# A change to a kernel

A Trainium2 kernel in raw Bass. Each change is traced through the code before it is run; then its result is given, and at the end why.

## The inputs

From the reference program:

~~~python
kernel_name = 'mk_adj_ffn_d2_adj_r2_53ece6'
~~~

The reference program's inputs, by name, type and shape:

~~~text
x: float32 [128, 64, 128]
adj: float32 [128, 64, 64]
L0_gnn_fc_w: float32 [128, 1024]
L0_gnn_fc_b: float32 [1024]
L0_gnn_q_w: float32 [128, 1]
L0_gnn_q_b: float32 [1]
L0_gnn_k_w: float32 [128, 1]
L0_gnn_k_b: float32 [1]
L0_gnn_fp_w: float32 [1024, 128]
L0_gnn_fp_b: float32 [128]
L0_ffn_route_id: int32 [64]
L0_ffn_Wi: float32 [256, 128]
L0_ffn_bi: float32 [256]
L0_ffn_Wr: float32 [2, 16, 256, 256]
L0_ffn_br: float32 [2, 16, 256]
L0_ffn_Ws: float32 [2, 1, 256, 256]
L0_ffn_bs: float32 [2, 1, 256]
L0_ffn_Wo: float32 [128, 256]
L0_ffn_bo: float32 [128]
L1_gnn_W: float32 [128, 128]
L1_gnn_b: float32 [128]
L1_ffn_W_gat: float32 [128, 16]
L1_ffn_att_src: float32 [4, 4]
L1_ffn_att_dst: float32 [4, 4]
L1_ffn_b_gat: float32 [16]
L1_ffn_ln_gamma: float32 [16]
L1_ffn_ln_beta: float32 [16]
L1_ffn_W1: float32 [4, 128, 256]
L1_ffn_b1: float32 [4, 256]
L1_ffn_W2: float32 [4, 256, 128]
L1_ffn_b2: float32 [4, 128]
L1_ffn_edge_index: int32 [2, 524288]
~~~

## The kernel

This version passes the check below. Parts that the changes do not touch are left out, as marked.

~~~python
from contextlib import ExitStack
import concourse.bass as bass
from concourse import mybir
F32 = mybir.dt.float32
BF16 = mybir.dt.bfloat16
I32 = mybir.dt.int32
U32 = mybir.dt.uint32
ALU = mybir.AluOpType
ACT = mybir.ActivationFunctionType
AX = mybir.AxisListType
P = 128
NODES = 8192
HI = NODES // P
EDGES = 524288
EPP = EDGES // P
SEGS = 4
SEG = EPP // SEGS
ROUNDS = 11
SLOTS = 8 * ROUNDS
COLS = SEGS * SLOTS
EPOCHS = -(-SEG // SLOTS)
LIST = EPOCHS * COLS
BATCH = 8
# ... lines 24 to 31 stand in the diff
        def ps(name, shape, dt=F32):
            return ctx.enter_context(nc.psum_tensor("e_" + name, shape, dt))
        def sem(name):
            return ctx.enter_context(nc.semaphore("e_" + name))
        src = sb("src", [P, SEG], I32)
        dst = sb("dst", [P, SEG], I32)
# ... lines 38 to 40 left out
        lo = sb("lo", [P, EPP], BF16)
        hi = sb("hi", [P, EPP], BF16)
        tmp = sb("tmp", [P, SEG], I32)
        counts = sb("counts", [P, SEGS])
# ... lines 45 to 51 left out
        iota_i = sb("iota_i", [P, P], I32)
        iota = sb("iota", [P, P], BF16)
        ident = sb("ident", [P, P], BF16)
# ... lines 55 to 62 stand in the diff
        dec2 = sb("dec2", [P, COLS], I32)
# ... lines 64 to 69 stand in the diff
        hi8 = sb("hi8", [P, 2, BATCH], I32)
        lo8b = sb("lo8b", [P, 2, BATCH], BF16)
        hi8b = sb("hi8b", [P, 2, BATCH], BF16)
        same = sb("same", [P, 2, BATCH, P], BF16)
        loT = sb("loT", [P, 2, BATCH, P])
        hist = sb("hist", [P, 2, HI])
# ... lines 76 to 82 stand in the diff
        ps_loT = ps("ps_loT", [P, BATCH, P], BF16)
        loaded = [sem(f"loaded{s}") for s in range(SEGS)]
# ... lines 85 to 96 stand in the diff
            @block.sync
            def _(sp):
                for s in range(SEGS):
                    if s:
                        sp.wait_ge(decoded, s)
# ... lines 102 to 110 stand in the diff
                nc.gpsimd.iota(edge_steps[:, :], pattern=[[SLOTS, EPOCHS]], base=0, channel_multiplier=0,
                               allow_small_or_imprecise_dtypes=True).then_inc(consts, 1)
                nc.gpsimd.memset(ident[:, :], 0.0).then_inc(consts, 1)
                nc.gpsimd.memset(ident_hi[:, :], 0.0).then_inc(consts, 1)
                nc.gpsimd.memset(later[:, :], 0.0).then_inc(consts, 1)
# ... lines 116 to 127 left out
            def _(dve):
                def link(ins):
                    steps[0] += 1
                    ins.then_inc(chain, 1)
                    dve.wait_ge(chain, steps[0])
                for s in range(SEGS):
# ... lines 134 to 147 left out
                    link(nc.vector.tensor_scalar(mask[:, :], src[:, :], float(NODES - 1), 256.0, ALU.is_lt, ALU.mult))
                    link(nc.vector.tensor_tensor(hi[:, q], tmp[:, :], mask[:, :], ALU.add))
# ... lines 150 to 165 stand in the diff
                link(nc.vector.tensor_reduce(n_epochs_f[:, :], edge_steps[:, :], AX.X, ALU.add))
# ... lines 167 to 190 stand in the diff
            @block.vector
            def _(dve):
                ne = dve.value_load(n_epochs[0:1, 0:1], min_val=1, max_val=EPOCHS)
# ... lines 194 to 216 left out
                    def link(ins):
                        nonlocal k
                        k += 1
                        ins.then_inc(chain2, 1)
                        dve.wait_ge(chain2, ep * N2 + k)
# ... lines 222 to 236 left out
        rows = sem("rows")
# ... lines 238 to 242 left out
        ranked = sem("ranked")
        rchain = sem("rchain")
        lstored = sem("lstored")
        rstored = sem("rstored")
        topped = sem("topped")
        last_steps = sem("last_steps")
# ... lines 249 to 262 stand in the diff
                nc.gpsimd.partition_all_reduce(top_rank[:, 1:2], top_rank[:, 0:1], P,
                                               bass.bass_isa.ReduceOp.max).then_inc(topped, 1)
            @block.tensor
            def _(pe):
                n = pe.value_load(n_epochs[0:1, 1:2], min_val=1, max_val=EPOCHS * BPE // 2)
                nc.tensor.matmul(ps_hist[:, 0:HI], zeros[:, :], zeros[:, 0:HI], start=True, stop=False,
                                 skip_group_check=True).then_inc(hist_up, 1)
# ... lines 270 to 298 left out
            def _(act):
                act.sem_inc(loT_sb, 1)
                n = act.value_load(n_epochs[0:1, 1:2], min_val=1, max_val=EPOCHS * BPE // 2)
                with act.Fori(0, n) as i:
                    for u in (0, 1):
                        g = 2 * i + u
                        act.wait_ge(loT_ps, g + 1)
                        nc.scalar.copy(loT[:, u], ps_loT[:, :, :]).then_inc(loT_sb, 1)
                        for k in range(BATCH):
                            act.wait_ge(hist_up, g * BATCH + k + 1)
                            nc.scalar.copy(hist[:, k % 2], ps_hist[:, 0:HI]).then_inc(hist_sb, 1)
            @block.vector
            def _(dve):
# ... lines 312 to 321 left out
                    def link(ins):
                        nonlocal k
                        k += 1
                        ins.then_inc(dchain, 1)
                        dve.wait_ge(dchain, i * NC + k)
# ... lines 327 to 340 left out
                    def link(ins):
                        nonlocal k
                        k += 1
                        ins.then_inc(rchain, 1)
                        dve.wait_ge(rchain, i * NR + k)
# ... lines 346 to 355 left out
                with dve.Fori(0, n) as i:
                    onehots(i, 0, 0)
# ... lines 358 to 372 stand in the diff
                dve.sem_inc(topped, 1)
# ... lines 374 to 379 left out
TILES = NODES // P
DIM = 128
HEADS = 8
NB = 64
# ... lines 384 to 390 left out
GH = 4
GE = 4
GAT = GH * GE
ROW = GAT + GH
COLS24 = GAT + 2 * GH
def node_layers(nc, w, x_all, hg_all, xT_dram, table):
    with ExitStack() as ctx:
        def sb(name, shape, dt=F32):
            return ctx.enter_context(nc.sbuf_tensor("n_" + name, shape, dt))
        def ps(name, shape, dt=F32):
            return ctx.enter_context(nc.psum_tensor("n_" + name, shape, dt))
        def sem(name):
            return ctx.enter_context(nc.semaphore("n_" + name))
        M = sb("M", [P, HEADS, DIM])
# ... lines 405 to 416 left out
        ones = sb("ones", [1, P])
# ... lines 418 to 424 left out
        A = [ps_all[u][0] for u in (0, 1)]
        Z = [ps_all[u][1] for u in (0, 1)]
        U = [[ps_all[u][2], ps_all[u][3]] for u in (0, 1)]
        wdram = nc.dram_tensor("n_weff", [EXP0, P, WROW], F32).ap()
        with ExitStack() as tctx:
            def tsb(name, shape, dt=F32):
                return tctx.enter_context(nc.sbuf_tensor("s_" + name, shape, dt))
# ... lines 432 to 437 left out
            small = tsb("small", [1, 2 * DIM])
# ... lines 439 to 447 left out
            consts = tsem("consts")
# ... lines 449 to 515 left out
                    def link(ins):
                        k[0] += 1
                        ins.then_inc(chain, 1)
                        dve.wait_ge(chain, k[0])
# ... lines 520 to 554 left out
                def _(pe):
                    pe.wait_ge(folded, 1)
                    for h in range(HEADS):
                        nc.tensor.matmul(A[h // 4][:, (h % 4) * DIM:(h % 4 + 1) * DIM], fcT[:, h], fp[:, h],
                                         start=True, stop=True)
                        nc.tensor.matmul(Z[0][:, 2 * h:2 * h + 2], fcT[:, h], qk[:, 0:2], start=True, stop=True)
                    for h in range(HEADS):
                        nc.tensor.matmul(Z[1][0:1, 0:DIM], fcb[:, h:h + 1], fp[:, h], start=(h == 0),
                                         stop=(h == HEADS - 1))
                    nc.tensor.matmul(Z[1][0:1, DIM:DIM + HEADS], qk[:, 2:3], fcb[:, :], start=True,
                                     stop=True).then_inc(folded, 1)
# ... lines 566 to 586 left out
        prime = sb("prime", [1, 2, TILES], I32)
        VT = sb("VT", [P, 2, P])
        NCH = 42
        S = {n: sem(n) for n in (
            "dve", "init", "consts2", "ve_ready", "rstd_ready", "f_ready", "tr", "fT_ready", "kq", "q_in_sel", "kd_ready",
            "z_ready", "sub", "exp", "attn", "atT_ps", "atT_sb", "U_ps", "UT0", "UT1", "y", "neg", "sig",
            "H1", "h1r", "L1", "h2r", "L2", "h3r", "fo", "w_ready0", "w_ready1", "L2free", "fd", "V", "Vsb",
            "gnn", "carrier", "hg", "hg_sb", "xT0", "xT1", "stored")}
# ... lines 595 to 598 left out
        with nc.Block() as block:
# ... lines 600 to 648 left out
                    def link(ins):
                        nonlocal cnt
                        cnt += 1
                        ins.then_inc(S["dve"], 1)
                        dve.wait_ge(S["dve"], i * NCH + cnt)
# ... lines 654 to 656 left out
                            dve.sem_inc(S["carrier"], 1)
                            link(nc.vector.bn_stats(stats[:, u], xt))
                            dve.sem_inc(S["carrier"], 1)
# ... lines 660 to 773 left out
            def _(pe):
# ... lines 775 to 777 left out
                with pe.Fori(0, TILES // 2) as i:
# ... lines 779 to 797 left out
                        pe.sem_inc(S["carrier"], 1)
# ... lines 799 to 854 left out
                    tr(2, lambda u: (S["f_ready"], 6 * i + 4 + u + 1))
# ... lines 856 to 870 stand in the diff
        def sem(name):
            return ctx.enter_context(nc.semaphore("m_" + name))
        slots = nc.dram_tensor("m_slots", [CAP, ROW], F32).ap()
        Y = nc.dram_tensor("m_Y", [TILES, P, GE * DIM], F32).ap()
        counts = sb("counts", [P, 4], I32)
        m0 = sb("m0", [P, TILES, GH])
        den = sb("den", [P, TILES, GH])
        num = sb("num", [P, TILES, GAT])
        t4 = sb("t4", [P, TILES, GH])
        t4b = sb("t4b", [P, TILES, GH])
# ... lines 881 to 883 left out
        with nc.Block() as block:
            @block.sync
            def _(sp):
                sp.dma_start(counts[:, :], counts_dram).then_inc(cload, 16)
                sp.wait_ge(cload, 16)
        with ExitStack() as c1:
# ... lines 890 to 899 stand in the diff
            b2 = sb1("b2", [1, GE * DIM])
            ones = sb1("ones", [1, P])
# ... lines 902 to 921 stand in the diff
            mx = sb1("mx", [P, GT, GH])
            m1 = sb1("m1", [P, GT, GH])
            sc = sb1("sc", [P, GT, GH])
            prod = sb1("prod", [P, GT * K * GAT])
# ... lines 926 to 935 stand in the diff
            HALF = "(t p k) c -> p t (k c)"
# ... lines 937 to 946 stand in the diff
                        for g in range(GROUPS):
# ... lines 948 to 953 stand in the diff
                            sp.wait_ge(S["ellfree"], ro * GROUPS + g + 1)
                            sp.dma_start(ell[:, u].rearrange("p (t n) -> p t n", t=GT),
                                         sl[:, g * GT:(g + 1) * GT]).then_inc(els[u], 16)
                        sp.wait_ge(S["ellfree"], ro * GROUPS + GROUPS + 2)
                        sp.sem_inc(S["carrier"], 1)
                @block.gpsimd
                def _(pool):
# ... lines 961 to 992 stand in the diff
                    cnt = [0]
                    def link(ins):
                        cnt[0] += 1
                        ins.then_inc(S["dve"], 1)
                        dve.wait_ge(S["dve"], cnt[0])
                    def bt(ap):
                        return ap.unsqueeze(2).to_broadcast([P, TILES, GH])
# ... lines 1000 to 1006 stand in the diff
                    link(nc.vector.tensor_tensor(zc[:, :, :], adst,
                                                 last[:, GAT:ROW].unsqueeze(1).to_broadcast([P, TILES, GH]), ALU.add))
# ... lines 1009 to 1017 left out
                    dve.sem_inc(S["init"], 1)
# ... lines 1019 to 1021 left out
                    for h in range(GH):
                        q = slice(h * GE, (h + 1) * GE)
                        link(nc.vector.tensor_tensor(num[:, :, q], hg_all[:, :, q], t4[:, :, h:h + 1].to_broadcast([P, TILES, GE]), ALU.mult))
                        link(nc.vector.tensor_tensor(prod[:, 0:TILES * GE].rearrange("p (t e) -> p t e", t=TILES),
                                                     last[:, q].unsqueeze(1).to_broadcast([P, TILES, GE]),
# ... lines 1027 to 1064 stand in the diff
                            gk += 1
                            ins.then_inc(S["dvg"], 1)
                            dve.wait_ge(S["dvg"], ro * NG + gk)
                        for g in range(GROUPS):
# ... lines 1069 to 1093 left out
                            dve.sem_inc(S["ellfree"], 1)
                            link(nc.vector.tensor_reduce(part[:, :, :], prod[:, :].rearrange("p (t k f) -> p t f k", t=GT, k=K),
                                                         AX.X, ALU.add))
# ... lines 1097 to 1108 stand in the diff
                            pe.wait_ge(xls[u], 16 * (i + 1))
                            for c in range(GE * 2):
                                pe.wait_ge(S["gelu"], g * 8 + c + 1)
# ... lines 1112 to 1127 stand in the diff
                                     (w2[:, :, :, :].rearrange("p e c o -> p (e c) o"),
                                      w["W2"].rearrange("e (c p) o -> p (e c) o", p=P)),
# ... lines 1130 to 1144 stand in the diff
                            g = 2 * i + u
                            for c in range(GE * 2):
# ... lines 1147 to 1149 left out
                                nc.scalar.activation(hh[:, c], ps1[c % 4][:, :], ACT.Gelu, bias=b1[:, c:c + 1]).then_inc(S["gelu"], 1)
                            if more:
                                act.dma_start(xg[:, u], xT_dram[:, bass.ds((g + 2) * MG, MG)]).then_inc(xls[u], 16)
# ... lines 1153 to 1166 stand in the diff
                    with act.Fori(0, nr) as ro:
                        for g in range(GROUPS):
                            act.wait_ge(S["ex_in"], ro * GROUPS + g + 1)
                            nc.scalar.activation(sc[:, :, :], sc[:, :, :], ACT.Exp)
                            nc.scalar.activation(zk[:, :], zk[:, :], ACT.Exp).then_inc(S["ex_out"], 1)
        with ExitStack() as c2:
            def sb2(name, shape, dt=F32):
                return c2.enter_context(nc.sbuf_tensor("m2_" + name, shape, dt))
# ... lines 1175 to 1193 left out
            with nc.Block() as block:
                @block.sync
                def _(sp):
                    for dst, src in ((bg, w["b_gat"]), (gam, w["gamma"]), (bet, w["beta"])):
                        sp.dma_start(dst[:, :], src.partition_broadcast(P)).then_inc(S2["ld"], 16)
                    with sp.Fori(0, TILES // NY) as i:
                        for t in range(NY):
                            sp.wait_ge(S2["yfree"], i * NY + t + 1)
                            sp.sem_inc(S2["carrier"], 1)
                            sp.dma_start(yl[:, t], Y[bass.ds(i * NY + t, 1)].squeeze(0)).then_inc(ys[t], 16)
                    for t in range(NY):
                        sp.wait_ge(ys[t], 16 * (TILES // NY))
                @block.gpsimd
                def _(pool):
                    nc.gpsimd.memset(hf[:, :], -0.5).then_inc(S2["pw"], 1)
                    pool.wait_ge(S2["pw"], 2)
                    nc.gpsimd.tensor_tensor(r2[:, :], r1[:, :], hf[:, :], ALU.pow).then_inc(S2["pwd"], 1)
                @block.scalar
                def _(act):
                    act.wait_ge(S2["ex"], 1)
                    nc.scalar.activation(g4[:, :, :], g4[:, :, :], ACT.Exp).then_inc(S2["exd"], 1)
                    with act.Fori(0, TILES // OG) as i:
                        act.wait_ge(S2["comb"], OG * i + OG)
                        act.dma_start(xo[:, bass.ds(i * OG, OG)], x_all[:, bass.ds(i * OG, OG)]).then_inc(S2["stored"], 16)
                    act.wait_ge(S2["stored"], 16 * (TILES // OG))
                @block.vector
                def _(dve):
                    cnt = [0]
                    def link(ins):
                        cnt[0] += 1
                        ins.then_inc(S2["dve"], 1)
                        dve.wait_ge(S2["dve"], cnt[0])
# ... lines 1226 to 1267 left out
                    with dve.Fori(0, TILES // NY) as i:
                        for t in range(NY):
                            dve.wait_ge(ys[t], 16 * (i + 1))
                            xt = x_all[:, bass.ds(i * NY + t, 1), :].squeeze(1)
                            for e in range(GE):
                                gs = g4[:, bass.ds(i * NY + t, 1), e:e + 1].squeeze(1)
                                ins = nc.vector.scalar_tensor_tensor(out=xt, in0=yl[:, t, e * DIM:(e + 1) * DIM], scalar=gs,
# ... lines 1275 to 1279 left out
                            dve.sem_inc(S2["yfree"], 1)
_ARGS = ("x", "adj", "adjT", "fcT", "fp", "fcbT", "q_w", "k_w", "q_b", "k_b", "fp_b", "WiT", "biT", "WoT", "bo", "gWT",
         "gb", "Wgat", "att_src", "att_dst", "route", "WsT", "bsT", "WrT", "brT", "b_gat", "gamma", "beta", "W1", "b1T",
# ... lines 1283 to 1298 stand in the diff
    from concourse.bass_utils import run_bass_kernel_spmd
    g = {k: np.asarray(v) for k, v in inputs.items()}
# ... lines 1301 to 1334 left out
~~~

## The check

Each version is built for the chip and then run in the instruction-level simulator with its race detector on. The run must end, and the outputs must be finite and agree with the reference within bounds. A version can fail by a data race, a semaphore race, a deadlock, NaN or inf, wrong values, a read of memory that it has not written, or a refusal by the build. The simulator fills memory that was never written with NaN and refuses most reads of bytes that still belong to an earlier tile.

## Change 1, to the kernel above

~~~diff
--- before.py
+++ after.py
@@ -24,8 +24,9 @@
 BPE = COLS // BATCH
 HB = 16
 TAG = 0x20000000
+K = 16
 SB = 13
-def sort_edges(nc, edge_index, n_clamped, lists, counts_out):
+def sort_edges(nc, edge_index, hist_keys, lists, counts_out):
     with ExitStack() as ctx:
         def sb(name, shape, dt=F32):
             return ctx.enter_context(nc.sbuf_tensor("e_" + name, shape, dt))
@@ -55,8 +56,8 @@
         ident_hi = sb("ident_hi", [P, P], BF16)
         later = sb("later", [P, P], BF16)
         zeros = sb("zeros", [P, P], BF16)
-        oh_lo = sb("oh_lo", [P, 2, HB, P], BF16)
-        oh_hi = sb("oh_hi", [P, 2, HB, HI], BF16)
+        oh_lo = sb("oh_lo", [P, 2, BATCH, P], BF16)
+        oh_hi = sb("oh_hi", [P, 2, BATCH, HI], BF16)
         picked = sb("picked", [P, COLS])
         picked_i = picked[:, :].bitcast(I32)
         dec = sb("dec", [P, COLS], I32)
@@ -64,6 +65,7 @@
         node_d = sb("node_d", [P, LIST])
         node_s = sb("node_s", [P, LIST], I32)
         rank = sb("rank", [P, LIST])
+        slotf = sb("slotf", [P, LIST])
         d8 = sb("d8", [P, 2, BATCH])
         d8i = sb("d8i", [P, 2, BATCH], I32)
         lo8 = sb("lo8", [P, 2, BATCH], I32)
@@ -76,7 +78,6 @@
         before = sb("before", [P, 2, BATCH])
         inside = sb("inside", [P, 2, BATCH])
         masked = sb("masked", [P, 2, BATCH, HI])
-        clamped = sb("clamped", [P, HI])
         ps_hist = ps("ps_hist", [P, 512])
         ps_row = ps("ps_row", [P, 2, BATCH, P])
         ps_base = ps("ps_base", [P, 2, BATCH, HI])
@@ -85,12 +86,8 @@
         consts = sem("consts")
         decoded = sem("decoded")
         chain = sem("chain")
-        made = sem("onehots_made")
-        free = sem("onehots_free")
-        hdone = sem("clamped_hist_done")
         counted = sem("counted")
         maxed = sem("maxed")
-        ready = sem("epochs_ready")
         stored = sem("stored")
         steps = [0]
         with nc.Block() as block:
@@ -102,9 +99,10 @@
                     e = edge_index.rearrange("two (p e) -> two p e", p=P)
                     sp.dma_start(src[:, :], e[0, :, s * SEG:(s + 1) * SEG]).then_inc(loaded[s], 16)
                     sp.dma_start(dst[:, :], e[1, :, s * SEG:(s + 1) * SEG]).then_inc(loaded[s], 16)
-                sp.wait_ge(ready, 2)
-                sp.dma_start(n_clamped, clamped[:, :]).then_inc(stored, 16)
-                sp.wait_ge(stored, 16)
+                sp.wait_ge(decoded, SEGS)
+                sp.dma_start(hist_keys[0], lo[:, :]).then_inc(stored, 16)
+                sp.dma_start(hist_keys[1], hi[:, :]).then_inc(stored, 16)
+                sp.wait_ge(stored, 32)
             @block.gpsimd
             def _(pool):
                 nc.gpsimd.iota(iota_i[:, :], pattern=[[1, P]], base=0, channel_multiplier=0).then_inc(consts, 1)
@@ -150,16 +148,6 @@
                     dve.sem_inc(decoded, 1)
                 dve.sem_inc(counted, 1)
                 dve.wait_ge(consts, 11)
-                with dve.Fori(0, EPP // HB // 2) as i:
-                    for u in (0, 1):
-                        q = bass.ds((2 * i + u) * HB, HB)
-                        dve.wait_ge(free, 2 * i + u + 1)
-                        nc.vector.tensor_tensor(oh_lo[:, u], lo[:, q].unsqueeze(2).to_broadcast([P, HB, P]),
-                                                iota[:, :].unsqueeze(1).to_broadcast([P, HB, P]),
-                                                ALU.is_equal).then_inc(made, 1)
-                        nc.vector.tensor_tensor(oh_hi[:, u], hi[:, q].unsqueeze(2).to_broadcast([P, HB, HI]),
-                                                iota[:, 0:HI].unsqueeze(1).to_broadcast([P, HB, HI]),
-                                                ALU.is_equal).then_inc(made, 1)
                 dve.wait_ge(maxed, 1)
                 link(nc.vector.tensor_reduce(top[:, :], countmax[:, :], AX.X, ALU.max))
                 link(nc.vector.tensor_scalar(edge_steps[:, :], edge_steps[:, :], top[:, 0:1], None, ALU.is_lt))
@@ -167,24 +155,6 @@
                 link(nc.vector.tensor_scalar(n_epochs_f[:, :], n_epochs_f[:, :], 1.0, None, ALU.max))
                 link(nc.vector.tensor_copy(n_epochs[:, 0:1], n_epochs_f[:, :]))
                 link(nc.vector.tensor_scalar(n_epochs[:, 1:2], n_epochs_f[:, :], float(BPE // 2), None, ALU.mult))
-                dve.sem_inc(ready, 1)
-                dve.wait_ge(hdone, 1)
-                nc.vector.tensor_copy(clamped[:, :], ps_hist[:, 0:HI]).then_inc(ready, 1)
-            @block.tensor
-            def _(pe):
-                pe.sem_inc(free, 2)
-                pe.wait_ge(consts, 11)
-                nc.tensor.matmul(ps_hist[:, 0:HI], zeros[:, :], zeros[:, 0:HI], start=True, stop=False,
-                                 skip_group_check=True)
-                with pe.Fori(0, EPP // HB // 2) as i:
-                    for u in (0, 1):
-                        pe.wait_ge(made, 2 * (2 * i + u + 1))
-                        for k in range(HB):
-                            mm = nc.tensor.matmul(ps_hist[:, 0:HI], oh_lo[:, u, k], oh_hi[:, u, k], start=False,
-                                                  stop=False, skip_group_check=True)
-                        mm.then_inc(free, 1)
-                nc.tensor.matmul(ps_hist[:, 0:HI], zeros[:, :], zeros[:, 0:HI], start=False, stop=True,
-                                 skip_group_check=True).then_inc(hdone, 1)
         carrier = sem("carrier")
         chain2 = sem("chain2")
         with nc.Block() as block:
@@ -249,14 +219,14 @@
         with nc.Block() as block:
             @block.sync
             def _(sp):
-                sp.dma_start(lists[0], node_d[:, :]).then_inc(lstored, 16)
                 sp.dma_start(lists[1], node_s[:, :].bitcast(F32)).then_inc(lstored, 16)
                 sp.wait_ge(ranked, 1)
                 sp.dma_start(lists[2], rank[:, :]).then_inc(rstored, 16)
+                sp.dma_start(lists[0], slotf[:, :]).then_inc(rstored, 16)
                 sp.wait_ge(ranked, 2)
                 sp.dma_start(counts_out, n_epochs[:, :]).then_inc(rstored, 16)
-                sp.wait_ge(lstored, 32)
-                sp.wait_ge(rstored, 32)
+                sp.wait_ge(lstored, 16)
+                sp.wait_ge(rstored, 48)
             @block.gpsimd
             def _(pool):
                 pool.wait_ge(topped, 1)
@@ -358,15 +328,15 @@
                     onehots(i, 1, 1)
                     ranks(i, 0)
                     ranks(i, 1)
-                dve.sem_inc(ranked, 1)
                 valid = node_d
                 seq = [0]
                 def link(ins):
                     seq[0] += 1
                     ins.then_inc(last_steps, 1)
                     dve.wait_ge(last_steps, seq[0])
-                dve.wait_ge(lstored, 32)
-                dve.wait_ge(ranked, 1)
+                link(nc.vector.scalar_tensor_tensor(out=slotf[:, :], in0=node_d[:, :], scalar=float(K), in1=rank[:, :],
+                                                    op0=ALU.mult, op1=ALU.add))
+                dve.sem_inc(ranked, 1)
                 link(nc.vector.tensor_scalar(valid[:, :], node_d[:, :], float(NODES), None, ALU.is_lt))
                 link(nc.vector.tensor_tensor(valid[:, :], valid[:, :], rank[:, :], ALU.mult))
                 link(nc.vector.tensor_reduce(top_rank[:, 0:1], valid[:, :], AX.X, ALU.max))
@@ -856,15 +826,15 @@
                     for u in (0, 1):
                         pe.wait_ge(S["fT_ready"], 6 * i + 4 + u + 1)
                         nc.tensor.matmul(A[u][:, 0:COLS24], fT[:, u], w24[:, :], start=True, stop=True).then_inc(S["hg"], 1)
-K = 16
 CAP = NODES * K
 OUTSIDE = float(4 * CAP)
 EMPTY = -1e30
 GT = 8
 GROUPS = TILES // GT
+NBUF = 4
 MG = 512
 GAT_SLOPE = 0.2
-def edge_and_expert_layers(nc, w, x_all, hg_all, xT_dram, table, n_clamped, lists, counts_dram, out):
+def edge_and_expert_layers(nc, w, x_all, hg_all, xT_dram, table, hist_keys, lists, counts_dram, out):
     with ExitStack() as ctx:
         def sb(name, shape, dt=F32):
             return ctx.enter_context(nc.sbuf_tensor("m_" + name, shape, dt))
@@ -890,10 +860,21 @@
             def sb1(name, shape, dt=F32):
                 return c1.enter_context(nc.sbuf_tensor("m1_" + name, shape, dt))
             ps1 = [c1.enter_context(nc.psum_tensor(f"m1_p{k}", [P, 512], F32)) for k in range(4)]
-            ps2 = [c1.enter_context(nc.psum_tensor(f"m1_q{k}", [P, 512], F32)) for k in range(4)]
-            node_d = sb1("node_d", [P, LIST])
-            node_s = sb1("node_s", [P, LIST])
-            rank = sb1("rank", [P, LIST])
+            ps2 = [c1.enter_context(nc.psum_tensor(f"m1_q{k}", [P, 512], F32)) for k in range(2)]
+            ps_hist = c1.enter_context(nc.psum_tensor("m1_hist", [P, 512], F32))
+            slotf = sb1("slotf", [P, COLS])
+            node_s = sb1("node_s", [P, COLS])
+            rank = sb1("rank", [P, COLS])
+            ok = sb1("ok", [P, COLS])
+            ok2 = sb1("ok2", [P, COLS])
+            slot_i = sb1("slot_i", [P, COLS], I32)
+            lo = sb1("lo", [P, EPP], BF16)
+            hi = sb1("hi", [P, EPP], BF16)
+            bins_i = sb1("bins_i", [P, P, HB], I32)
+            bins = sb1("bins", [P, P, HB], BF16)
+            oh_lo = sb1("oh_lo", [P, 2, P, HB], BF16)
+            oh_hi = sb1("oh_hi", [P, 2, HI, HB], BF16)
+            zeros = sb1("zeros", [P, P], BF16)
             w1 = sb1("w1", [P, GE, HID])
             b1 = sb1("b1", [P, GE * 2])
             w2 = sb1("w2", [P, GE, 2, DIM])
@@ -902,20 +883,15 @@
             xg = sb1("xg", [P, 2, MG])
             hh = sb1("hh", [P, GE * 2, MG])
             yb = sb1("yb", [P, 4, GE * DIM])
-            prime = sb1("prime", [1, 6, 4], I32)
+            prime = sb1("prime", [1, 4 + NBUF, 4], I32)
             fill = sb1("fill", [P, K, ROW])
             nclamp = sb1("nclamp", [P, TILES])
             last = sb1("last", [P, ROW])
             has = sb1("has", [P, TILES])
-            rel = sb1("rel", [P, 2, 8])
-            in1 = sb1("in1", [P, 2, 8])
-            ok = sb1("ok", [P, 2, 8])
-            big = sb1("big", [P, 2, 8])
-            slot = sb1("slot", [P, 2, 8])
-            round0 = sb1("round0", [P, 1])
-            src8 = sb1("src8", [P, 2, 8], I32)
-            slot8 = sb1("slot8", [P, 2, 8], I32)
-            rows = sb1("rows", [P, 2, 8, ROW])
+            round_lo = sb1("round_lo", [P, 1])
+            src8 = sb1("src8", [P, NBUF, 8], I32)
+            slot8 = sb1("slot8", [P, NBUF, 8], I32)
+            rows = sb1("rows", [P, NBUF, 8, ROW])
             ell = sb1("ell", [P, 2, GT * K * ROW])
             zk = sb1("zk", [P, GT * K * GH])
             zl = sb1("zl", [P, GT * K * GH])
@@ -926,10 +902,10 @@
             part = sb1("part", [P, GT, GAT])
             S = {n: c1.enter_context(nc.semaphore("m1_" + n)) for n in (
                 "wl", "small", "consts", "xl0", "xl1", "xfree", "l1", "gelu", "l2", "ysb", "yst0", "yst1", "yst2", "yst3",
-                "filled", "idx", "idx_dma", "gat0", "gat1", "sca0", "sca1", "scattered", "ell0", "ell1", "ellfree", "round_done",
+                "filled", "keys", "lists", "lists_free", "pool", "pidx", "gat0", "gat1", "gat2", "gat3", "sca0", "sca1", "sca2", "sca3", "scattered", "made", "free", "hist", "ell0", "ell1", "ellfree", "round_done",
                 "dve", "dvc", "dvg", "carrier", "ex_in", "ex_out", "init", "epochs")}
-            gat = [S["gat0"], S["gat1"]]
-            sca = [S["sca0"], S["sca1"]]
+            gat = [S[f"gat{u}"] for u in range(NBUF)]
+            sca = [S[f"sca{u}"] for u in range(NBUF)]
             els = [S["ell0"], S["ell1"]]
             xls = [S["xl0"], S["xl1"]]
             yst = [S[f"yst{t}"] for t in range(4)]
@@ -937,10 +913,11 @@
             with nc.Block() as block:
                 @block.sync
                 def _(sp):
-                    for dst, src in ((node_d[:, :], lists[0]), (node_s[:, :], lists[1]), (rank[:, :], lists[2]),
-                                     (nclamp[:, :], n_clamped), (last[:, :], table[NODES - 1].partition_broadcast(P))):
-                        sp.dma_start(dst, src).then_inc(S["small"], 16)
+                    for dst, src in ((lo[:, :], hist_keys[0]), (hi[:, :], hist_keys[1])):
+                        sp.dma_start(dst, src).then_inc(S["keys"], 16)
+                    sp.dma_start(last[:, :], table[NODES - 1].partition_broadcast(P)).then_inc(S["small"], 16)
                     nr = sp.value_load(counts[0:1, 2:3], min_val=1, max_val=EDGES // K)
+                    ne = sp.value_load(counts[0:1, 0:1], min_val=1, max_val=EPOCHS)
                     sp.wait_ge(S["consts"], 3)
                     sl = slots.rearrange(HALF, p=P, k=K)
                     with sp.Fori(0, nr) as ro:
@@ -948,6 +925,11 @@
                             sp.dma_start(sl[:, g * GT:(g + 1) * GT],
                                          fill[:, :, :].rearrange("p k c -> p (k c)").unsqueeze(1).to_broadcast([P, GT, K * ROW])
                                          ).then_inc(S["filled"], 16)
+                        with sp.Fori(0, ne) as ep:
+                            sp.wait_ge(S["lists_free"], ro * ne + ep + 1)
+                            sp.sem_inc(S["carrier"], 1)
+                            for dst, src in ((slotf, lists[0]), (node_s, lists[1]), (rank, lists[2])):
+                                sp.dma_start(dst[:, :], src[:, bass.ds(ep * COLS, COLS)]).then_inc(S["lists"], 16)
                         sp.wait_ge(S["scattered"], ro + 1)
                         for g in range(GROUPS):
                             u = g % 2
@@ -961,32 +943,82 @@
                     nc.gpsimd.memset(ones[:, :], 1.0).then_inc(S["consts"], 1)
                     nc.gpsimd.memset(fill[:, :, 0:GAT], 0.0).then_inc(S["consts"], 1)
                     nc.gpsimd.memset(fill[:, :, GAT:ROW], EMPTY).then_inc(S["consts"], 1)
+                    nc.gpsimd.memset(zeros[:, :], 0.0).then_inc(S["consts"], 1)
+                    nc.gpsimd.iota(bins_i[:, :, :], pattern=[[1, P], [0, HB]], base=0,
+                                   channel_multiplier=0).then_inc(S["consts"], 1)
+                    nc.gpsimd.memset(round_lo[:, :], 0.0).then_inc(S["consts"], 1)
+                    pool.sem_inc(S["lists_free"], 1)
                     nr = pool.value_load(counts[0:1, 2:3], min_val=1, max_val=EDGES // K)
-                    nit = pool.value_load(counts[0:1, 1:2], min_val=1, max_val=LIST // 16)
-                    for u in (0, 1):
-                        pool.dma_start(prime[:, u], counts_dram[0:1, :]).then_inc(sca[u], 16)
+                    ne = pool.value_load(counts[0:1, 0:1], min_val=1, max_val=EPOCHS)
+                    IT = COLS // 8 // NBUF
+                    NPE = 9
+                    NPR = 1
+                    first = sca[0].num
+                    def gathers(u):
+                        for k in range(8):
+                            nc.gpsimd.indirect_dma_start(
+                                out=rows[:, u, k], out_offset=None, in_=table,
+                                in_offset=bass.IndirectOffsetOnAxis(ap=src8[:, u, k:k + 1].bitcast(U32), axis=0)
+                            ).then_inc(gat[u], 16)
+                    def scatters(u):
+                        for k in range(8):
+                            nc.gpsimd.indirect_dma_start(
+                                out=slots, out_offset=bass.IndirectOffsetOnAxis(ap=slot8[:, u, k:k + 1].bitcast(U32), axis=0),
+                                in_=rows[:, u, k], in_offset=None, bounds_check=CAP - 1, oob_is_err=False
+                            ).then_inc(sca[u], 16)
+                    pool.wait_ge(S["consts"], 6)
                     with pool.Fori(0, nr) as ro:
-                        pool.wait_ge(S["filled"], (ro + 1) * 16 * GROUPS)
-                        with pool.Fori(ro * nit, ro * nit + nit) as it:
-                            for u in (0, 1):
-                                pool.wait_ge(S["idx"], 2 * it + u + 1)
-                                pool.wait_ge(sca[u], 128 * it + 16)
+                        with pool.Fori(0, ne) as ep:
+                            q = ro * ne + ep
+                            k = 0
+                            def link(ins):
+                                nonlocal k
+                                k += 1
+                                ins.then_inc(S["pool"], 1)
+                                pool.wait_ge(S["pool"], q * NPE + ro + k)
                                 pool.sem_inc(S["carrier"], 1)
-                                for k in range(8):
-                                    nc.gpsimd.indirect_dma_start(
-                                        out=rows[:, u, k], out_offset=None, in_=table,
-                                        in_offset=bass.IndirectOffsetOnAxis(ap=src8[:, u, k:k + 1].bitcast(U32), axis=0)
-                                    ).then_inc(gat[u], 16)
-                            for u in (0, 1):
-                                pool.wait_ge(gat[u], 128 * it + 128)
+                            for u in range(NBUF):
+                                pool.dma_start(prime[:, u], counts_dram[0:1, :]).then_inc(sca[u], 16)
+                            pool.wait_ge(S["lists"], 48 * (q + 1))
+                            pool.sem_inc(S["carrier"], 1)
+                            g_ts, g_tt = nc.gpsimd.tensor_scalar, nc.gpsimd.tensor_tensor
+                            link(g_ts(rank[:, :], rank[:, :], round_lo[:, 0:1], None, ALU.subtract))
+                            link(g_ts(ok[:, :], rank[:, :], 0.0, None, ALU.is_ge))
+                            link(g_ts(ok2[:, :], rank[:, :], float(K), None, ALU.is_lt))
+                            link(g_tt(ok[:, :], ok[:, :], ok2[:, :], ALU.mult))
+                            link(g_ts(slotf[:, :], slotf[:, :], round_lo[:, 0:1], None, ALU.subtract))
+                            link(g_tt(slotf[:, :], slotf[:, :], ok[:, :], ALU.mult))
+                            link(g_ts(ok[:, :], ok[:, :], -OUTSIDE, OUTSIDE, ALU.mult, ALU.add))
+                            link(g_tt(slotf[:, :], slotf[:, :], ok[:, :], ALU.add))
+                            link(nc.gpsimd.tensor_copy(slot_i[:, :], slotf[:, :]))
+                            assert k == NPE
+                            pool.wait_ge(S["filled"], (ro + 1) * 16 * GROUPS)
+                            pool.sem_inc(S["carrier"], 1)
+                            with pool.Fori(0, IT) as it:
+                                for u in range(NBUF):
+                                    pool.wait_ge(sca[u], 128 * it + 16)
+                                    pool.sem_inc(S["carrier"], 1)
+                                    c8 = bass.ds((it * NBUF + u) * 8, 8)
+                                    nc.gpsimd.tensor_copy(src8[:, u], node_s[:, c8].bitcast(I32)).then_inc(S["pidx"], 1)
+                                    nc.gpsimd.tensor_copy(slot8[:, u], slot_i[:, c8]).then_inc(S["pidx"], 1)
+                                    pool.wait_ge(S["pidx"], (q * IT + it) * 2 * NBUF + 2 * u + 2)
+                                    pool.sem_inc(S["carrier"], 1)
+                                    gathers(u)
+                                    if u:
+                                        pool.wait_ge(gat[u - 1], 128 * it + 128)
+                                        pool.sem_inc(S["carrier"], 1)
+                                        scatters(u - 1)
+                                pool.wait_ge(gat[NBUF - 1], 128 * it + 128)
                                 pool.sem_inc(S["carrier"], 1)
-                                for k in range(8):
-                                    nc.gpsimd.indirect_dma_start(
-                                        out=slots, out_offset=bass.IndirectOffsetOnAxis(ap=slot8[:, u, k:k + 1].bitcast(U32), axis=0),
-                                        in_=rows[:, u, k], in_offset=None, bounds_check=CAP - 1, oob_is_err=False
-                                    ).then_inc(sca[u], 16)
-                        for u in (0, 1):
-                            pool.wait_ge(sca[u], (ro * nit + nit) * 128 + 16)
+                                scatters(NBUF - 1)
+                            for u in range(NBUF):
+                                pool.wait_ge(sca[u], 128 * IT + 16)
+                            pool.sem_inc(S["carrier"], 1)
+                            pool.dma_reset(range(gat[0].num, gat[0].num + 2 * NBUF))
+                            pool.sem_clear(range(gat[0].num, gat[0].num + 2 * NBUF))
+                            pool.sem_inc(S["lists_free"], 1)
+                        nc.gpsimd.tensor_scalar(round_lo[:, :], round_lo[:, :], float(K), None, ALU.add).then_inc(S["pool"], 1)
+                        pool.wait_ge(S["pool"], (ro * ne + ne) * NPE + ro + 1)
                         pool.sem_inc(S["scattered"], 1)
                 @block.vector
                 def _(dve):
@@ -1000,7 +1032,20 @@
                     def lrelu(dst, src):
                         return nc.vector.scalar_tensor_tensor(out=dst, in0=src, scalar=GAT_SLOPE, in1=src,
                                                               op0=ALU.mult, op1=ALU.max)
-                    dve.wait_ge(S["small"], 16 * 5)
+                    dve.wait_ge(S["consts"], 6)
+                    link(nc.vector.tensor_copy(bins[:, :, :], bins_i[:, :, :]))
+                    dve.wait_ge(S["keys"], 32)
+                    with dve.Fori(0, EPP // HB // 2) as i:
+                        for u in (0, 1):
+                            c = bass.ds((2 * i + u) * HB, HB)
+                            dve.wait_ge(S["free"], 2 * i + u + 1)
+                            nc.vector.tensor_tensor(oh_lo[:, u], lo[:, c].unsqueeze(1).to_broadcast([P, P, HB]),
+                                                    bins[:, :, :], ALU.is_equal).then_inc(S["made"], 1)
+                            nc.vector.tensor_tensor(oh_hi[:, u], hi[:, c].unsqueeze(1).to_broadcast([P, HI, HB]),
+                                                    bins[:, 0:HI, :], ALU.is_equal).then_inc(S["made"], 1)
+                    dve.wait_ge(S["hist"], 1)
+                    link(nc.vector.tensor_copy(nclamp[:, :], ps_hist[:, 0:HI]))
+                    dve.wait_ge(S["small"], 16)
                     zc = t4b
                     link(nc.vector.tensor_tensor(t4[:, :, :], asrc, adst, ALU.add))
                     link(lrelu(t4[:, :, :], t4[:, :, :]))
@@ -1027,38 +1072,10 @@
                                                      zc[:, :, h:h + 1].to_broadcast([P, TILES, GE]), ALU.mult))
                         link(nc.vector.tensor_tensor(num[:, :, q], num[:, :, q],
                                                      prod[:, 0:TILES * GE].rearrange("p (t e) -> p t e", t=TILES), ALU.add))
-                    link(nc.vector.memset(round0[:, :], 0.0))
                     nr = dve.value_load(counts[0:1, 2:3], min_val=1, max_val=EDGES // K)
-                    nit = dve.value_load(counts[0:1, 1:2], min_val=1, max_val=LIST // 16)
-                    base = cnt[0]
                     dve.sem_inc(S["ellfree"], 2)
-                    NG = 14 * GROUPS + 1
-                    NI = 18
+                    NG = 14 * GROUPS
                     with dve.Fori(0, nr) as ro:
-                        with dve.Fori(0, nit) as it:
-                            itt = ro * nit + it
-                            k = 0
-                            def link(ins):
-                                nonlocal k
-                                k += 1
-                                ins.then_inc(S["dvc"], 1)
-                                dve.wait_ge(S["dvc"], itt * NI + k)
-                            for u in (0, 1):
-                                q = bass.ds((2 * it + u) * 8, 8)
-                                dve.wait_ge(sca[u], 128 * itt + 16)
-                                link(nc.vector.tensor_copy(src8[:, u], node_s[:, q].bitcast(I32)))
-                                link(nc.vector.tensor_scalar(rel[:, u], rank[:, q], round0[:, 0:1], None, ALU.subtract))
-                                link(nc.vector.tensor_scalar(in1[:, u], rel[:, u], float(K), None, ALU.is_lt))
-                                link(nc.vector.scalar_tensor_tensor(out=ok[:, u], in0=rel[:, u], scalar=0.0, in1=in1[:, u],
-                                                                    op0=ALU.is_ge, op1=ALU.mult))
-                                link(nc.vector.scalar_tensor_tensor(out=slot[:, u], in0=node_d[:, q], scalar=float(K),
-                                                                    in1=rel[:, u], op0=ALU.mult, op1=ALU.add))
-                                link(nc.vector.tensor_scalar(big[:, u], ok[:, u], 1.0, -OUTSIDE, ALU.subtract, ALU.mult))
-                                link(nc.vector.tensor_tensor(slot[:, u], slot[:, u], ok[:, u], ALU.mult))
-                                link(nc.vector.tensor_tensor(slot[:, u], slot[:, u], big[:, u], ALU.add))
-                                link(nc.vector.tensor_copy(slot8[:, u], slot[:, u]))
-                                dve.sem_inc(S["idx"], 1)
-                            assert k == NI
                         gk = 0
                         def link(ins):
                             nonlocal gk
@@ -1097,12 +1114,22 @@
                             n4 = num[:, gt].rearrange("p t (h e) -> p t h e", h=GH)
                             link(nc.vector.tensor_tensor(n4, n4, sc[:, :, :].unsqueeze(3).to_broadcast([P, GT, GH, GE]), ALU.mult))
                             link(nc.vector.tensor_tensor(num[:, gt], num[:, gt], part[:, :, :], ALU.add))
-                        link(nc.vector.tensor_scalar(round0[:, :], round0[:, :], float(K), None, ALU.add))
                         assert gk == NG, gk
                 @block.tensor
                 def _(pe):
-                    pe.wait_ge(S["consts"], 3)
+                    pe.sem_inc(S["free"], 2)
+                    pe.wait_ge(S["consts"], 6)
+                    nc.tensor.matmul(ps_hist[:, 0:HI], zeros[:, :], zeros[:, 0:HI], start=True, stop=False,
+                                     skip_group_check=True)
                     pe.wait_ge(S["wl"], 64)
+                    HPG = EPP // HB // (NODES // MG)
+                    def hist_batch(g, n):
+                        u = n % 2
+                        pe.wait_ge(S["made"], 2 * (g * HPG + n + 1))
+                        for c in range(HB):
+                            mm = nc.tensor.matmul(ps_hist[:, 0:HI], oh_lo[:, u, :, c], oh_hi[:, u, :, c], start=False,
+                                                  stop=False, skip_group_check=True)
+                        mm.then_inc(S["free"], 1)
                     with pe.Fori(0, NODES // MG // 2) as i:
                         for u in (0, 1):
                             g = 2 * i + u
@@ -1112,16 +1139,21 @@
                                 mm = nc.tensor.matmul(ps1[c % 4][:, :], w1[:, c // 2, (c % 2) * P:(c % 2 + 1) * P], xg[:, u],
                                                       start=True, stop=True)
                                 mm.then_inc(S["l1"], 1)
+                                hist_batch(g, c)
                             pe.wait_ge(S["gelu"], g * 8 + 8 + 4)
                             for t in range(4):
                                 pe.wait_ge(S["ysb"], g * 4 + t + 1)
                                 for e in range(GE):
-                                    nc.tensor.matmul(ps2[t][:, e * DIM:(e + 1) * DIM], ones[:, :],
+                                    nc.tensor.matmul(ps2[t % 2][:, e * DIM:(e + 1) * DIM], ones[:, :],
                                                      b2[:, e * DIM:(e + 1) * DIM], start=True, stop=False)
                                     for c in (0, 1):
-                                        mm = nc.tensor.matmul(ps2[t][:, e * DIM:(e + 1) * DIM], hh[:, 2 * e + c, t * P:(t + 1) * P],
+                                        mm = nc.tensor.matmul(ps2[t % 2][:, e * DIM:(e + 1) * DIM], hh[:, 2 * e + c, t * P:(t + 1) * P],
                                                               w2[:, e, c], start=False, stop=(c == 1))
                                 mm.then_inc(S["l2"], 1)
+                                hist_batch(g, 8 + 2 * t)
+                                hist_batch(g, 9 + 2 * t)
+                    nc.tensor.matmul(ps_hist[:, 0:HI], zeros[:, :], zeros[:, 0:HI], start=False, stop=True,
+                                     skip_group_check=True).then_inc(S["hist"], 1)
                 @block.scalar
                 def _(act):
                     for dst, src in ((w1[:, :, :], w["W1"].rearrange("e d h -> d e h")), (b1[:, :], w["b1T"]),
@@ -1130,15 +1162,12 @@
                                      (b2[:, :], w["b2"].rearrange("e o -> (e o)").unsqueeze(0))):
                         act.dma_start(dst, src).then_inc(S["wl"], 16)
                     for t in range(4):
-                        act.dma_start(prime[:, 2 + t], counts_dram[0:1, :]).then_inc(yst[t], 16)
+                        act.dma_start(prime[:, NBUF + t], counts_dram[0:1, :]).then_inc(yst[t], 16)
                     act.sem_inc(S["gelu"], 4)
                     act.sem_inc(S["l2"], 4)
-                    act.sem_inc(S["ysb"], 4)
+                    act.sem_inc(S["ysb"], 2)
                     for u in (0, 1):
                         act.dma_start(xg[:, u], xT_dram[:, u * MG:(u + 1) * MG]).then_inc(xls[u], 16)
-                    act.wait_ge(S["init"], 1)
-                    nc.scalar.activation(t4[:, :, :], t4[:, :, :], ACT.Exp).then_inc(S["init"], 1)
-                    nc.scalar.activation(t4b[:, :, :], t4b[:, :, :], ACT.Exp).then_inc(S["init"], 1)
                     act.wait_ge(S["wl"], 64)
                     def groups(i, more):
                         for u in (0, 1):
@@ -1153,14 +1182,17 @@
                             for t in range(4):
                                 act.wait_ge(S["l2"], g * 4 + t + 5)
                                 act.wait_ge(yst[t], 16 * g + 16)
-                                nc.scalar.copy(yb[:, t], ps2[t][:, :]).then_inc(S["ysb"], 1)
-                                act.wait_ge(S["ysb"], g * 4 + t + 5)
+                                nc.scalar.copy(yb[:, t], ps2[t % 2][:, :]).then_inc(S["ysb"], 1)
+                                act.wait_ge(S["ysb"], g * 4 + t + 3)
                                 act.dma_start(Y[bass.ds(g * 4 + t, 1)].squeeze(0) if more else Y[g * 4 + t],
                                               yb[:, t]).then_inc(yst[t], 16)
                     pairs = NODES // MG // 2
                     with act.Fori(0, pairs - 1) as i:
                         groups(i, True)
                     groups(pairs - 1, False)
+                    act.wait_ge(S["init"], 1)
+                    nc.scalar.activation(t4[:, :, :], t4[:, :, :], ACT.Exp).then_inc(S["init"], 1)
+                    nc.scalar.activation(t4b[:, :, :], t4b[:, :, :], ACT.Exp).then_inc(S["init"], 1)
                     for t in range(4):
                         act.wait_ge(yst[t], 16 * (NODES // MG) + 16)
                     nr = act.value_load(counts[0:1, 2:3], min_val=1, max_val=EDGES // K)
@@ -1283,16 +1315,16 @@
          "W2", "b2", "edges")
 def program(nc, w, out):
     lists = nc.dram_tensor("edge_lists", [3, P, LIST], F32).ap()
-    n_clamped = nc.dram_tensor("clamped_counts", [P, TILES], F32).ap()
+    hist_keys = nc.dram_tensor("hist_keys", [2, P, EPP], BF16).ap()
     counts = nc.dram_tensor("loop_counts", [P, 4], I32).ap()
     xT = nc.dram_tensor("features_T", [P, NODES], F32).ap()
     table = nc.dram_tensor("gat_table", [NODES, ROW], F32).ap()
-    sort_edges(nc, w["edges"], n_clamped, lists, counts)
+    sort_edges(nc, w["edges"], hist_keys, lists, counts)
     with ExitStack() as ctx:
         x_all = ctx.enter_context(nc.sbuf_tensor("x_all", [P, TILES, DIM], F32))
         hg_all = ctx.enter_context(nc.sbuf_tensor("hg_all", [P, TILES, COLS24], F32))
         node_layers(nc, w, x_all, hg_all, xT, table)
-        edge_and_expert_layers(nc, w, x_all, hg_all, xT, table, n_clamped, lists, counts, out)
+        edge_and_expert_layers(nc, w, x_all, hg_all, xT, table, hist_keys, lists, counts, out)
 def kernel(**inputs):
     import numpy as np
     import concourse.bacc as bacc
~~~

### Trace

1. Hunks in order.
- Constants: `K = 16` moves up. `oh_lo`/`oh_hi` shrink to BATCH, `slotf` [P, LIST] is added, and `clamped` with sems made/free/hdone/ready goes.
- First block: SP stores `lo`, `hi` to `hist_keys`. The DVE one-hot loop and the PE block are removed.
- Rank block: `lists[0]` becomes `slotf`, with changed lstored/rstored counts.
- Last phase: ps2 goes from 4 banks to 2 and `ps_hist` is added. Lists are loaded per epoch, and Pool computes slots with NBUF = 4 buffers and clears gat/sca every epoch.
- The histogram is interleaved with the expert matmuls on PE. ACT's two early Exps move behind the groups. NG loses its extra 1.

2. First block. `sp.wait_ge(decoded, SEGS)` needs 4, and DVE's `dve.sem_inc(decoded, 1)` runs once per segment behind linked writes such as the one to `hi[:, q]`. Two stores of 16 each meet `stored` 32. The removed PE block took hdone, free and made with it. Their waits in DVE (`free`, `hdone`) and SP (`ready`) are removed too, so no printed wait is orphaned. The later PE block opens `ps_hist` with its own `start=True` matmul, so it does not lean on the removed one.

3. Rank block. Does `valid = node_d` overwrite bytes still being stored? `lists[0]` is now stored from `slotf`, and nothing stores node_d. The `slotf` op reads node_d and rank, and its link waits before `ranked` is raised. The next op overwrites node_d only after that link. `rank` is only read afterwards. Stores: node_s gives lstored 16; rank, slotf and counts give rstored 48. Both match the waits. The fills for columns beyond the used epochs are in left-out lines. The old `valid` ops read the same full width of both tensors at this point, so those bytes must already be written.

4. Space. Old lists: 3 × 4224 × 4 = 50688 B. New: six [P,352] tiles 8448, lo/hi 16384, bins_i 8192, bins 4096, oh_lo 2·128·16·2 = 8192, oh_hi 4096, zeros 256; sum 49664. rows grows by 1280, src8/slot8 by 128 and prime by 32, while the five old small tiles (320) vanish. Net growth is about 96 B. PSUM: 4 + 2 + 1 = 7 banks of 8.

5. Histogram production. `consts` receives six Pool increments: ones, two fills, zeros, iota, round_lo. Waits of 6 in DVE, PE and Pool fit; SP's wait of 3 is met by the first three, which come from one FIFO engine and cover `fill`. DVE runs 128 trips of 2, so 256 batches. `free` starts at 2. Batch 0 waits 1, batch 1 waits 2, and batch 2 waits 3, which needs PE's batch 0. Batch 255 waits 256, met after 254 batches. PE waits `made` at 2(n+1). HPG = 4096/16/16 = 16; c gives batches 0..7 and t gives 8..15, so 16 groups consume 256. The parity `n % 2` equals DVE's u since 16g is even. PE completes matmuls in order, so `mm.then_inc(free)` covers all 16.

6. Are the values right? `bins_i` has step 1 over 128 and step 0 over 16, so bins[b, c] = b, exact in bf16. `lo[:, c].unsqueeze(1)` broadcasts along b. The matmul picks `oh_lo[:, u, :, c]` [P,128] and `oh_hi[:, u, :, c]` [P,64], giving the [128,64] output as before. A hi raised by 256 matches no bin under 64. Accumulation sits alone in its bank, opened by `start=True` and closed before `hist`; ps1/ps2 `start=True` matmuls clear other banks only. DVE reads after `hist` 1, so there is no bank collision there.

7. ps2 halving. ACT seeds `ysb` with 2. PE waits g·4+t+1: t=0 needs 1, t=1 needs 2, t=2 needs 3, which is ACT's first copy, exactly the last reader of bank 0. ACT after its copy waits g·4+t+3 = 2 + copies so far. For g=15, t=3 this is 66 = 2 + 64. `l2` keeps its seed of 4 and wait of +5.

8. Deadlock question: DVE now stays in the histogram until PE has run nearly all expert groups, PE needs ACT's gelu, and ACT used to wait for `init` before its groups. The move of `act.wait_ge(S["init"], 1)` behind `groups(pairs - 1, False)` breaks that cycle. ACT's groups wait only on PE and DMAs in the printed lines. After `hist`, DVE computes, raises init, and ACT's Exps follow.

9. SP/Pool lists. Pool seeds lists_free with 1. SP at q = ro·ne+ep waits q+1, loads three tiles (+48), and Pool waits 48(q+1). Pool raises lists_free after its pidx waits and link waits, so all reads of slotf, rank and node_s are finished. Columns ep·352..+352 match the old nit = ne·22 steps of 16. SP issues fills before the epochs, then waits `scattered`; Pool waits `filled` at (ro+1)·128. Next-round fills follow the `ellfree` wait.

10. Pool arithmetic. `pool` count: 9 per epoch plus 1 per round. Epoch 0 of round 1 starts at ne·9+1, and the wait is q·9+ro+k = ne·9+1+k. The round-end wait (ro·ne+ne)·9+ro+1 agrees. Slot: rank−round_lo tested in [0,16); slotf−round_lo = node·16+rel; multiplied by ok, then plus 0 or 524288, beyond CAP−1 and dropped. All operands are SBUF, no PSUM, and values are exact below 2^24. Every dependent op has a wait, which covers the Q7 caveat.

11. Inner loop. IT = 352/8/4 = 11. pidx rises 8 per trip; u=3 waits (q·11+it)·8+8. For sca[u], prime gives 16; it=0 waits 16, it=5 waits 656, i.e. five scatter batches done before rows/src8/slot8[u] are reused. gat[u] waits 128·it+128; u=0..2 are waited by the following u, and u=3 after the loop. At the end sca is 1424 = 128·11+16 and gat 1408, all waited before `sem_clear`. Only Pool waits on these sems now, DVE's old sca waits being gone. The next prime is issued by Pool after the clear.

12. `range(gat[0].num, gat[0].num + 2 * NBUF)` presumes eight consecutive numbers. The name list puts gat0..3 and sca0..3 adjacent. Whether the allocator numbers them consecutively after earlier releases is not printed, and the Trainium skill does not say. If it does not, the later waits would be met early or strangers cleared.

13. DVE tail: round0's op is gone and NG = 14·GROUPS, guarded by the assert. `small` has one DMA, wait 16; `keys` two, wait 32. Prime rows NBUF+t reach 7 of 8.

14. No fault was found. The riskiest new access is the per-epoch clear of gat/sca, closed by `pool.wait_ge(sca[u], 128 * IT + 16)` and the gat waits in the last trip, with contiguous numbering left as the open point. A pass is expected.

Verdict before the run: it passes the check (chance of passing: 77 in 100).

### Result

The version passed the check.

## Why change 1 passed

A near version deadlocked:

~~~text
DeadlockException: Deadlock detected!
simulate(): machine quiescent with 11 timeline(s) still parked — deadlock:
  Core 0: ACT waits for DVE, DVE waits for PE, PE waits for ACT.
  The program has branches, so an instruction said to be still to come may never run.
  Core 0: ACT is stuck at I-4088 (Activation, kernel.py:1172): m1_init (Sem228) is 0 and must be >= 1. DVE I-2617 (EventSemaphore, just before kernel.py:1065) would add 1, but comes 25 instructions after I-4944, where DVE is stuck; 2 more instructions would add to it.
[cut]
~~~

From that version to this one:

~~~diff
--- before.py
+++ after.py
@@ -1169,7 +1169,4 @@
                     for u in (0, 1):
                         act.dma_start(xg[:, u], xT_dram[:, u * MG:(u + 1) * MG]).then_inc(xls[u], 16)
-                    act.wait_ge(S["init"], 1)
-                    nc.scalar.activation(t4[:, :, :], t4[:, :, :], ACT.Exp).then_inc(S["init"], 1)
-                    nc.scalar.activation(t4b[:, :, :], t4b[:, :, :], ACT.Exp).then_inc(S["init"], 1)
                     act.wait_ge(S["wl"], 64)
                     def groups(i, more):
@@ -1194,4 +1191,7 @@
                         groups(i, True)
                     groups(pairs - 1, False)
+                    act.wait_ge(S["init"], 1)
+                    nc.scalar.activation(t4[:, :, :], t4[:, :, :], ACT.Exp).then_inc(S["init"], 1)
+                    nc.scalar.activation(t4b[:, :, :], t4b[:, :, :], ACT.Exp).then_inc(S["init"], 1)
                     for t in range(4):
                         act.wait_ge(yst[t], 16 * (NODES // MG) + 16)
~~~

The easiest place to break is the ring of DVE, PE and ACT. DVE now builds the one-hots before it computes `t4`, and it raises `init` only after `dve.wait_ge(S["hist"], 1)`. PE raises `hist` after all 16 expert groups, and those need ACT's gelu. ACT must therefore run its groups before waiting for `init`. The placement of `act.wait_ge(S["init"], 1)` after `groups(pairs - 1, False)` ensures this. The rule is read from the code: an in-order stream must not wait for something that its own later work enables.

The near version had that wait and both Exps before `groups`. Its message shows ACT stuck with `m1_init` at 0, needing 1, and DVE's increment still to come. The part of the message shown names the ring but not the semaphores of the other two waits. By the code they are likely these. `gelu` is seeded with 4, so PE passes c = 0 to 3, runs histogram batches 0 to 3, and stops at c = 4, which needs 5. `free` is then 2 + 4 = 6, and DVE's batch 6 needs 7.

The moved block is the only difference between the two versions, and the present one completes.

On a chip. No chip run of this version is shown, and a pass in the simulator leaves that open.

The trace in hindsight. The forecast was right. Step 8 decided it and names the cycle that the near version hit. One of its phrases is loose and one is false. "until PE has run nearly all expert groups" holds for the one-hot loop, whose last batch needs 254 of PE's 256 batches, but DVE then waits for `hist`, raised after all 16 groups. "ACT's groups wait only on PE and DMAs": they also wait on `ysb`, which ACT's own copy raises. Neither changes the outcome. Step 12 left the numbering of `gat` and `sca` open. The pass shows no harm from it in this build but does not print the numbers. Step 3 inferred that unused columns are written from the old `valid` ops, since the fills are left out; the pass agrees. The byte sums of step 4 and the counts of steps 5, 7, 9, 10 and 11 recount correctly.

To carry over. When work is moved so that one engine raises a semaphore only after a loop on a second engine, and that loop needs a third, check that the third does not wait for that semaphore before its own part of the loop. Count the seeds to find the trip where each engine would stop.
